# A change to a kernel

A Trainium2 kernel in raw Bass. Each change is traced through the code before it is run; then its result is given, and at the end why.

## The inputs

The reference program's inputs, by name, type and shape:

~~~text
x: float32 [3125, 256]
src: int32 [50000]
dst: int32 [50000]
edge_attr_16: float32 [50000, 16]
edge_weight: float32 [50000]
L0_gnn_weight_l: float32 [256, 256]
L0_gnn_bias_l: float32 [256]
L0_gnn_weight_r: float32 [256, 256]
L0_gnn_bias_r: float32 [256]
L0_ffn_gate_w: float32 [256, 8]
L0_ffn_gate_b: float32 [8]
L0_ffn_w1: float32 [8, 256, 1024]
L0_ffn_b1: float32 [8, 1024]
L0_ffn_w2: float32 [8, 1024, 256]
L0_ffn_b2: float32 [8, 256]
L1_gnn_W_l: float32 [256, 256]
L1_gnn_b_l: float32 [256]
L1_gnn_W_r: float32 [256, 256]
L1_gnn_b_r: float32 [256]
L1_gnn_W_e: float32 [16, 256]
L1_gnn_att: float32 [4, 64]
L1_gnn_W_res: float32 [256, 256]
L1_gnn_bias: float32 [256]
L1_ffn_gate_w: float32 [256, 8]
L1_ffn_gate_b: float32 [8]
L1_ffn_W1: float32 [8, 256, 512]
L1_ffn_b1: float32 [8, 512]
L1_ffn_W2: float32 [8, 512, 256]
L1_ffn_b2: float32 [8, 256]
~~~

## The kernel

This version passes the check below. Parts that the changes do not touch are left out, as marked.

~~~python
import math
from contextlib import ExitStack
import concourse.bass as bass
from concourse import mybir
F32 = mybir.dt.float32
BF16 = mybir.dt.bfloat16
I32 = mybir.dt.int32
ALU = mybir.AluOpType
ACT = mybir.ActivationFunctionType
AX = mybir.AxisListType
ENG = mybir.EngineType
P = 128
N = 3125
D = 256
NT = -(-N // P)
NPAD = NT * P
NLAST = N - (NT - 1) * P
E = 50000
EC = E // P
ETAIL = E - EC * P
COLS = EC + 1
SUB = 2
SUPER = SUB * P
U_NODE = 5
U_EDGE = 10
PACK, BITS = 5, 5
RUN_A, CHUNK_A, BATCH_A = 4, 15, 5
CHUNKS_A = EC // CHUNK_A + 1
BCOLS_A = 4
SLOTS_A = BCOLS_A * RUN_A
KCH_A = 8
KC_A = KCH_A * CHUNK_A
LOCAL_RUNS_A = BCOLS_A * P
PER_SUPER = SUPER // RUN_A
SUPERS = (E + CHUNKS_A * NT * (RUN_A - 1) + NT * (SUPER - RUN_A)) // SUPER
SUPER_ROWS = -(-SUPERS // 2) * 2 * SUPER
assert EC % CHUNK_A == 0 and SLOTS_A * P >= CHUNK_A * P + NT * (RUN_A - 1)
RUN = 8
CHUNK = 30
BATCH = 10
CHUNKS = EC // CHUNK
BCOLS = 4
SLOTS = BCOLS * RUN
LOCAL_BLOCKS = BCOLS * P
PER_BLOCK = P // RUN
U_CONV = 12
BLOCKS = -(-((E + CHUNKS * NT * (RUN - 1) + NT * (P - RUN)) // P) // U_CONV) * U_CONV
LANE_BITS = 12
PACK_E, BITS_E = 8, 3
PARTS_A = 6
ROOM_A = 8320
QUAD = 4
U_SEND = 8
assert LOCAL_BLOCKS * RUN >= (CHUNK + 1) * P + NT * (RUN - 1) - (P - ETAIL)
EPS = 1e-5
HEADS, HC = 4, 64
ED = 16
SLOPE = 0.2
REC_C = 4
STK = 6 * ED
A_SRC, A_LOC, A_STK = 0, 1, 2
A_ONE = A_STK + STK // 2
A_AUX = A_STK + 3 * ED // 2
REC_A = A_ONE + 1
WORDS_A = ED + 1
AUX = 1 + 3 * ED
ROW_L = D + HEADS
# ... lines 68 to 71 left out
FAR = 1.0e30
NO_EDGE = -1.0e4
BIGF = 3.4028234e38
def run_straight(n, unroll, lag, step, before=None):
    ctx = None
    for s in range(n + lag):
        if before and s % unroll == 0:
            ctx = before(s, ctx)
        step(s, s % unroll, s // unroll, ctx)
def run_steps(eng, n, unroll, lag, step, before=None, peel=1):
# ... lines 82 to 93 left out
def live(s, lag, n):
    return 0 <= s - lag < n if isinstance(s, int) else True
def wait(eng, sem, value):
    if not isinstance(value, int) or value > 0:
        eng.wait_ge(sem, value)
def packed(nc, words, n, bits, per, engine, largest):
    _, vals = nc.values_load_multi_w_load_instructions(
        words, engines=[engine], min_val=0, max_val=(1 << bits * per) - 1,
        skip_runtime_bounds_check_because="the words are packed of that many bits")
    def field(k):
        word, shift = vals[k // per], bits * (k % per)
        return ((word >> shift if shift else word) & ((1 << bits) - 1)).with_bounds(min_val=0, max_val=largest)
    return [field(k) for k in range(n)]
class Order:
    def __init__(self, eng, sem):
        self.eng, self.sem, self.n = eng, sem, 0
    def did(self, ins):
        ins.then_inc(self.sem, 1)
        self.n += 1
    def then(self):
        self.eng.wait_ge(self.sem, self.n)
def build(nc, a, out):
    keep = ExitStack()
    with keep:
        phase = {"sems": ExitStack(), "taken": [], "old": ExitStack(), "stale": []}
        def dma_sems(name, n):
            return [keep.enter_context(nc.semaphore(f"{name}{k}")) for k in range(n)]
        def sem(name):
            handle = phase["sems"].enter_context(nc.semaphore(name))
            phase["taken"].append(handle)
            return handle
        def next_phase():
            phase["old"].close()
            phase.update(old=phase["sems"], stale=phase["taken"], sems=ExitStack(), taken=[])
        def clear_stale(sp):
            for handle in phase["stale"]:
                sp.sem_clear(handle)
        def sb(name, shape, dt, ctx=keep):
            return ctx.enter_context(nc.sbuf_tensor(name, shape, dt))
        def dram(name, shape, dt=F32):
            return nc.dram_tensor(name, shape, dt, kind="Internal").ap()
# ... lines 135 to 169 left out
        K = dict(locals())
        with ExitStack() as sorting:
            T = sort_tensors(K, sorting)
# ... lines 173 to 202 left out
def sort_tensors(K, c):
    def t(name, shape, dt):
        return K["sb"]("s_" + name, shape, dt, c)
    return dict(
# ... lines 207 to 213 left out
        word_i=t("word_i", [P, 1], I32), high_i=t("high_i", [P, 1], I32),
        last_xt=t("last_xt", [P, 2, P], F32), w_r=t("w_r", [P, 2, D], F32))
def turned(K, T, s):
    if s == NT - 1:
        return T["last_xt"]
    return K["room_c"][:, s * D:(s + 1) * D].rearrange("p (k n) -> p k n", k=2)
# ... lines 220 to 239 left out
def prepare(nc, a, K, T):
    sem = K["sem"]
    with ExitStack() as c:
        used = [0]
        KCH = 4
        KC = KCH * CHUNK
        SPANS = [(k * KC, (k + 1) * KC) for k in range(CHUNKS // KCH)] + [(CHUNKS // KCH * KC, COLS)]
        HI, LO = 0, 32
        FIVE = NT // 5
        def t(name, shape, dt):
            words = math.prod(shape[1:])
            if used[0] + words > K["room_a"].shape[1]:
                return K["sb"]("p_" + name, shape, dt, c)
            used[0] += words
            v = K["room_a"][:, used[0] - words:used[0]].bitcast(dt)
            names = "a b c d"[0:2 * len(shape) - 3]
            sizes = dict(zip("abcd", shape[1:]))
            return v if len(shape) == 2 else v.rearrange(f"p ({names}) -> p {names}", **sizes)
# ... lines 258 to 282 left out
        HR = 3
# ... lines 284 to 294 left out
        FILL = BLOCKS // 8
        blank_c = t("blank_c", [P, FILL, REC_C], F32)
        w_r = T["w_r"]
        def xt(s):
            return turned(K, T, s)
        code_i, lane_i = t("code_i", [P, CHUNKS, SLOTS], I32), t("lane_i", [P, CHUNKS, SLOTS], I32)
        recs = t("recs", [P, CHUNKS, SLOTS, REC_C], F32)
# ... lines 302 to 306 left out
        NS = 3
        ps_s = [c.enter_context(nc.psum_tensor(f"p_ps_s{k}", [P, 512], F32)) for k in range(NS)]
        ps_t = c.enter_context(nc.psum_tensor("p_ps_t", [P, 2, P], F32))
        ps_h = [c.enter_context(nc.psum_tensor(f"p_ps_h{k}", [P, 2 * D], F32)) for k in range(2)]
        ps_g = [c.enter_context(nc.psum_tensor(f"p_ps_g{k}", [P, 512], F32)) for k in range(2)]
# ... lines 312 to 327 left out
        STARTS = [g * CHUNK for g in range(CHUNKS)] + [COLS]
        PER = CHUNK // BATCH
        BATCHES = [(g, STARTS[g] + k * BATCH, STARTS[g + 1] if k == PER - 1 else STARTS[g] + (k + 1) * BATCH)
                   for g in range(CHUNKS) for k in range(PER)]
        def node_of(k):
            s = k - k // 3 if k < len(BATCHES) else k - len(BATCHES) + NT + 1
            return s if k >= len(BATCHES) or k % 3 < 2 else None
        def main(v):
            return v[0:EC * P].rearrange("(p c) -> p c", c=EC)
        def tail(v):
            return v[EC * P:E].rearrange("(p o) -> p o", o=1)
        def of(tile, s):
            return tile[:, s, :]
        PIECES = [(0, 1)] + [(g, g + 2) for g in range(1, CHUNKS, 2)]
        def far(k):
            return k - (k + 1) // PER
        def near(k):
            return k % PER == PER - 1
        def piece_of(g):
            return next(n for n, (g0, g1) in enumerate(PIECES) if g0 <= g < g1)
        @block.sync
        def _(sp):
# ... lines 350 to 356 left out
            sp.dma_start(x[0:NLAST, NT - 1, :], a["x"][(NT - 1) * P:N, :]).then_inc(s_x, 16)
            for tile, name in ((w, "L0_gnn_weight_l"), (w_r, "L0_gnn_weight_r")):
                sp.dma_start(tile[:, :, :], a[name].rearrange("(k p) d -> p k d", p=P)).then_inc(s_w, 16)
            for k, name in enumerate(("L0_gnn_bias_l", "L0_gnn_bias_r")):
# ... lines 361 to 475 left out
            def apart(k):
                g, first, end = BATCHES[k]
                act.wait_ge(s_row, piece_of(g) + 1)
                wait(act, s_mm, k - HR + 1)
                for col in range(first, end):
                    ins = act.activation(hot_r[:, k % HR, col - first, :], K["iota_f"][:, :], ACT.Abs,
                                         bias=row_f[:, col:col + 1])
                ins.then_inc(s_far, 1)
            def equal(k):
                n = BATCHES[k][2] - BATCHES[k][1]
                act.wait_ge(s_far, far(k) + 1)
                act.activation(hot_r[:, k % HR, 0:n, :], hot_r[:, k % HR, 0:n, :], ACT.Relu, scale=-1.0, bias=1.0
                               ).then_inc(s_hr, 1)
# ... lines 489 to 513 left out
        def _(pe):
# ... lines 515 to 530 left out
            for b in range(NT):
                wait(pe, s_place, b - NS + 1)
                ps = ps_s[b % NS]
                pe.matmul(ps[:, 0:COLS], K["before_b"][:, :], of(onehot, b), start=True, stop=False)
                for k, (c0, c1) in enumerate(SPANS):
                    n = c1 - c0
                    pe.matmul(ps[:, c0:c1], by_col[0:n, k, b:b + 1].to_broadcast([n, P]),
                              upper[0:n, :] if n == KC else K["before_b"][0:n, 0:n], start=False, stop=False)
                pe.matmul(ps[:, 0:COLS], base_b[:, b:b + 1].to_broadcast([P, P]), wide[:, 0:COLS],
                          start=False, stop=True).then_inc(s_sum, 1)
            pe.wait_ge(s_w, 64)
# ... lines 542 to 572 left out
        def _(dve):
# ... lines 574 to 629 left out
            def own(first):
                return ident[:, first:first + CHUNKS].rearrange("p (g o) -> p g o", o=1).to_broadcast([P, CHUNKS, NT])
# ... lines 632 to 698 left out
            def decode(g):
                dve.wait_ge(s_code, g + 1)
                o.did(dve.tensor_scalar(of(lane_i, g), of(code_i, g), LANE_BITS, None, ALU.logical_shift_right))
                dve.tensor_scalar(recs[:, g, :, 0].bitcast(I32), of(code_i, g), (1 << LANE_BITS) - 1, None,
                                  ALU.bitwise_and).then_inc(s_recs, 1)
                o.then()
                dve.tensor_scalar(recs[:, g, :, 1], of(lane_i, g), -1.0, None, ALU.add).then_inc(s_recs, 1)
            dve.wait_ge(s_x, 32)
            for b in range(NT):
                dve.wait_ge(s_sum, b + 1)
                dve.tensor_tensor(of(cum, b), ps_s[b % NS][:, 0:COLS], of(onehot, b), ALU.mult).then_inc(s_place, 1)
                o.did(dve.bn_stats(of(stats, b), of(x, b)))
            o.then()
# ... lines 712 to 740 left out
                    def per_col(v):
                        return v.rearrange("p (k o) -> p k o", o=1)
                    def per_slot(v, width):
                        return v[:, 0:width].rearrange("p (o q) -> p o q", o=1).to_broadcast([P, n, width])
# ... lines 745 to 755 left out
def part_chunks(n):
    return range(n * BATCH_A, min((n + 1) * BATCH_A, CHUNKS_A))
def part_columns(g):
    return BCOLS_A if g < CHUNKS_A - 1 else 1
def part_sent(n):
    return 16 * sum(part_columns(g) for k in range(n % 2, n + 1, 2) for g in part_chunks(k))
def convolve(nc, a, K, T):
    sem = K["sem"]
    with ExitStack() as c:
        def t(name, shape, dt):
            return K["sb"]("c_" + name, shape, dt, c)
        U = U_CONV
        x = K["x"]
        RSLOTS = 3
        rec = t("rec", [P, RSLOTS, U, REC_C], F32)
        rows = K["room_a"][:, 0:U * D].rearrange("p (u d) -> p u d", d=D)
        hot = K["room_a"][:, U * D:U * (D + P)].rearrange("p (u n) -> p u n", n=P)
        NB, NS = 4, 4
        ps = [c.enter_context(nc.psum_tensor(f"c_ps{k}", [P, D], F32)) for k in range(NB)]
        ps_s = [c.enter_context(nc.psum_tensor(f"c_ps_s{k}", [P, 512], F32)) for k in range(NS)]
        s_rec = [sem(f"c_rec{k}") for k in range(RSLOTS)]
        s_rows = K["dma_sems"]("c_rows", U)
        s_hot, s_agg, s_add = (sem("c_" + n) for n in ("hot", "agg", "add"))
        s_dve, s_onehot, s_cnt, s_bycol, s_num, s_base, s_sum, s_place, s_row = (
            sem("c_" + n) for n in ("dve", "onehot", "cnt", "bycol", "num", "base", "sum", "place", "row"))
        s_far, s_hr, s_hf, s_mm, s_raw = (sem("c_" + n) for n in ("far", "hr", "hf", "mm", "raw"))
        s_word, s_room, s_attr, s_tab = (sem("c_" + n) for n in ("word", "room", "attr", "tab"))
        s_node, s_nadd = sem("c_node"), sem("c_nadd")
        LAG = 3
        WORDS = 40
        FIVE = NT // 5
        HI, LO = 0, 32
        SPANS = [(k * KC_A, (k + 1) * KC_A) for k in range(EC // KC_A)] + [(EC // KC_A * KC_A, COLS)]
        STARTS = [g * CHUNK_A for g in range(CHUNKS_A)] + [COLS]
        BATCHES = [(g, c0, min(c0 + BATCH_A, STARTS[g + 1]))
                   for g in range(CHUNKS_A) for c0 in range(STARTS[g], STARTS[g + 1], BATCH_A)]
        LAST_OF = {g: k for k, (g, _, _) in enumerate(BATCHES)}
        onehot = K["room_b"][:, 0:NT * COLS].rearrange("p (b c) -> p b c", b=NT)
        cum = T["cum"]
        flat_t, flat_c = (v[:, :, :].rearrange("p b c -> p (b c)") for v in (T["tot"], cum))
        attr = flat_t[:, 0:COLS * ED]
        GB = CHUNKS_A * NT
        def by_chunk(room, k):
            return room[:, k * GB:(k + 1) * GB].rearrange("p (g b) -> p g b", b=NT)
# ... lines 800 to 806 left out
        THIRD = CHUNKS_A // 3
        over = flat_c[:, NT * COLS - THIRD * BCOLS_A * NT:].rearrange("p (g j b) -> p g j b", j=BCOLS_A, b=NT)
        HR, HF = 3, 3
# ... lines 810 to 813 left out
        hot_q = flat_c[:, at_q:at_q + BATCH_A * SLOTS_A].rearrange("p (k q) -> p k q", q=SLOTS_A)
        attr_c = attr.rearrange("p (c e) -> p c e", e=ED)
        by_col = t("by_col", [P, len(SPANS), NT], BF16)
        base_f, base_b = t("base_f", [P, NT], F32), t("base_b", [P, NT], BF16)
        rows_of, wide = t("rows_of", [P, CHUNKS_A], F32), t("wide", [P, COLS], BF16)
        all_runs, until = t("all_runs", [P, NT], F32), t("until", [P, NT], F32)
        to_f = t("to_f", [P, CHUNKS_A, BCOLS_A], F32)
        row_f, slot_f, code = (t(n, [P, COLS], F32) for n in ("row_f", "slot_f", "code"))
        tail = t("tail", [P, 1], F32)
        IN_BANK = 512 // NT
        ps_col = ps_s[0][:, 0:len(SPANS) * NT].rearrange("p (k b) -> p k b", b=NT)
        ps_num = [ps_s[1][:, 0:IN_BANK * NT].rearrange("p (g b) -> p g b", b=NT),
                  ps_s[2][:, 0:(CHUNKS_A - IN_BANK) * NT].rearrange("p (g b) -> p g b", b=NT)]
        block = c.enter_context(nc.Block(no_gpsimd_drain=True))
        COUNT, NUM, SUMS, PERM = 10, 38, 58, 104
        NODE, EVERY = 117, 4
        def node_at(s):
            v, r = divmod(s - NODE, EVERY)
            return v if r == 0 and 0 <= v < NT else None
        def batch_at(s):
            k, r = divmod(s - PERM, 4)
            return (k, r) if 0 <= k < len(BATCHES) else (None, None)
        @block.sync
        def _(sp):
            for n in range(BLOCKS // U):
                wait(sp, s_hot, U * (n - RSLOTS + 1))
                wait(sp, s_rows[U - 1], 16 * (n - RSLOTS + 1))
                sp.dma_start(rec[:, n % RSLOTS, :, :], K["rec_c"][n * U * P:(n + 1) * U * P, :]
                             .rearrange("(k p) c -> p k c", p=P)).then_inc(s_rec[n % RSLOTS], 16)
                if n == RSLOTS - 1:
                    sp.wait_ge(s_room, 1)
# ... lines 845 to 854 left out
        def _(pool):
            for s in range(BLOCKS):
                n, k, u = s // U, s % U, s % U
                wait(pool, s_agg, s - U + 1)
                if k == 0:
                    pool.wait_ge(s_rec[n % RSLOTS], 16 * (n // RSLOTS) + 16)
                pool.nop(nofuse=True)
                pool.indirect_dma_start(rows[:, u, :], None, K["h_tab"],
                                        bass.IndirectOffsetOnAxis(ap=rec[:, n % RSLOTS, k, 0:1].bitcast(I32), axis=0)
                                        ).then_inc(s_rows[u], 16)
        @block.scalar
        def _(act):
# ... lines 867 to 871 left out
            def apart(k):
                _, first, end = BATCHES[k]
                wait(act, s_mm, k - HR + 1)
                for col in range(first, end):
                    ins = act.activation(hot_r[:, k % HR, col - first, :], K["iota_f"][:, :], ACT.Abs,
                                         bias=row_f[:, col:col + 1])
                ins.then_inc(s_far, 1)
            def equal(k):
                n = BATCHES[k][2] - BATCHES[k][1]
                act.wait_ge(s_far, k + 1)
                act.activation(hot_r[:, k % HR, 0:n, :], hot_r[:, k % HR, 0:n, :], ACT.Relu, scale=-1.0, bias=1.0
                               ).then_inc(s_hr, 1)
            act.wait_ge(s_row, 1)
            apart(0)
            for k in range(len(BATCHES) + 2):
                if k + 1 < len(BATCHES):
                    apart(k + 1)
                if k < len(BATCHES):
                    equal(k)
                for g in range(CHUNKS_A):
                    if LAST_OF[g] == k - 2:
                        act.wait_ge(s_mm, k - 1)
                        act.activation(K["sorted_a"][g], ps_s[g % 2][:, 0:SLOTS_A * WORDS_A], ACT.Copy).then_inc(s_raw, 1)
        @block.tensor
        def _(pe):
            for s in range(BLOCKS):
                u = s % U
                pe.wait_ge(s_hot, s + 1)
                pe.wait_ge(s_rows[u], 16 * (s // U) + 16)
                wait(pe, s_add, s - NB + 1)
                pe.matmul(ps[s % NB][:, :], hot[:, u, :], rows[:, u, :], start=True, stop=True).then_inc(s_agg, 1)
                if COUNT <= s < COUNT + NT:
                    b = s - COUNT
                    pe.wait_ge(s_onehot, b // FIVE + 1)
                    for k, (c0, c1) in enumerate(SPANS):
                        mm = pe.matmul(ps_col[0:c1 - c0, k, b:b + 1], onehot[:, b, c0:c1], K["ones_b"][:, 0:1],
                                       start=True, stop=True)
                    mm.then_inc(s_cnt, 1)
                if NUM <= s < NUM + 3:
                    pe.wait_ge(s_bycol, 2)
                    for g in range((s - NUM) * THIRD, (s - NUM + 1) * THIRD):
                        k, j = divmod(g, KCH_A)
                        n = SPANS[k][1] - SPANS[k][0]
                        mm = pe.matmul(ps_num[g // IN_BANK][:, g % IN_BANK, :],
                                       T["of_chunk_a"][0:n, j:j + 1].to_broadcast([n, P]), by_col[0:n, k, :],
                                       start=True, stop=True)
                    mm.then_inc(s_num, 1)
                if SUMS <= s < SUMS + NT:
                    b = s - SUMS
                    pe.wait_ge(s_base, 2)
                    wait(pe, s_place, b - NS + 1)
                    pe.matmul(ps_s[b % NS][:, 0:COLS], K["before_b"][:, :], onehot[:, b, :], start=True, stop=False)
                    for k, (c0, c1) in enumerate(SPANS):
                        n = c1 - c0
                        pe.matmul(ps_s[b % NS][:, c0:c1], by_col[0:n, k, b:b + 1].to_broadcast([n, P]),
                                  T["upper_a"][0:n, 0:n], start=False, stop=False)
                    pe.matmul(ps_s[b % NS][:, 0:COLS], base_b[:, b:b + 1].to_broadcast([P, P]), wide[:, :],
                              start=False, stop=True).then_inc(s_sum, 1)
                k, r = batch_at(s - 4)
                if k is not None:
                    g, first, end = BATCHES[k]
                    if r == 0:
                        pe.wait_ge(s_hr, k + 1)
                        pe.wait_ge(s_hf, k + 1)
                        if first == STARTS[g]:
                            pe.wait_ge(s_place, NT)
                            wait(pe, s_raw, g - 1)
                    for col in range(first + r, end if r == 3 else min(first + r + 1, end)):
                        mm = pe.matmul(ps_s[g % 2][:, 0:SLOTS_A * WORDS_A], hot_r[:, k % HR, col - first, :],
                                       hot_f[:, k % HF, col - first, :, :].rearrange("p q w -> p (q w)"),
                                       start=(col == STARTS[g]), stop=(col == STARTS[g + 1] - 1))
                        if col == end - 1:
                            mm.then_inc(s_mm, 1)
                v = node_at(s)
                if v is not None:
                    pe.wait_ge(s_place, NT)
                    wait(pe, s_nadd, v - 1)
                    for h in range(2):
                        mm = pe.matmul(ps_s[2 + v % 2][:, 0:D], turned(K, T, v)[:, h, :], T["w_r"][:, h, :],
                                       start=(h == 0), stop=(h == 1))
                    mm.then_inc(s_node, 1)
        @block.vector
        def _(dve):
            o = Order(dve, s_dve)
            bkt, key, dst = T["bkt_f"], T["key_i"], T["dst_i"]
            cnt, ends, shift, cnt_i = T["cnt"], T["ends"], T["shift"], T["cnt_i"]
            flat_gb, flat_bg = "p g b -> p (g b)", "p b g -> p (b g)"
            def own(first):
                return K["ident"][:, first:first + CHUNKS_A].rearrange("p (g o) -> p g o", o=1).to_broadcast(
                    [P, CHUNKS_A, NT])
            def keys(s):
                if s == 0:
                    dve.memset(attr[:, EC * ED:COLS * ED], 0.0).then_inc(s_room, 1)
                    o.did(dve.tensor_scalar(key[:, :], dst[:, :], 7, None, ALU.logical_shift_right))
                    o.then()
                if s == 1:
                    o.did(dve.tensor_copy(bkt[:, :], key[:, :]))
                    o.then()
                if s == 2:
                    o.did(dve.scalar_tensor_tensor(out=code[:, :], in0=bkt[:, :], scalar=-float(P),
                                                   in1=K["dst_f"][:, :], op0=ALU.mult, op1=ALU.add))
                    o.then()
                if s == 3:
                    o.did(dve.scalar_tensor_tensor(out=code[:, :], in0=code[:, :], scalar=float(1 << LANE_BITS),
                                                   in1=K["src_f"][:, :], op0=ALU.mult, op1=ALU.add))
                    o.then()
                if s == 5:
                    o.did(dve.tensor_scalar(code[:, :], code[:, :], float((1 << LANE_BITS) - NPAD), None, ALU.add))
                    o.did(dve.tensor_tensor(rows_of[:, :], K["ident"][:, HI:HI + CHUNKS_A], K["ident"][:, LO:LO + CHUNKS_A],
                                            ALU.add))
                    o.then()
                if s == 7:
                    o.did(dve.tensor_scalar(wide[:, 0:EC].rearrange("p (g c) -> p g c", c=CHUNK_A),
                                            rows_of[:, 0:CHUNKS_A - 1].rearrange("p (g o) -> p g o", o=1)
                                            .to_broadcast([P, CHUNKS_A - 1, CHUNK_A]), float(RUN_A), None, ALU.mult))
                    dve.tensor_scalar(wide[:, EC:COLS], rows_of[:, CHUNKS_A - 1:CHUNKS_A], float(RUN_A), None, ALU.mult
                                      ).then_inc(s_base, 1)
                if 4 <= s < 14 and s % 2 == 0:
                    k = (s - 4) // 2
                    some = slice(k * FIVE, (k + 1) * FIVE)
                    dve.tensor_tensor(onehot[:, some, :],
                                      T["iota_b"][:, some].rearrange("p (b o) -> p b o", o=1).to_broadcast([P, FIVE, COLS]),
                                      bkt[:, :].rearrange("p (o c) -> p o c", o=1).to_broadcast([P, FIVE, COLS]),
                                      ALU.is_equal).then_inc(s_onehot, 1)
# ... lines 996 to 1070 left out
                    def spread(v):
                        return v[:, some, :].rearrange("p g (o b) -> p g o b", o=1).to_broadcast([P, THIRD, BCOLS_A, NT])
# ... lines 1073 to 1087 left out
            def places(s):
                if SUMS + 2 <= s < SUMS + 2 + NT:
                    b = s - SUMS - 2
                    dve.wait_ge(s_sum, b + 1)
                    dve.tensor_tensor(cum[:, b, :], ps_s[b % NS][:, 0:COLS], onehot[:, b, :], ALU.mult
                                      ).then_inc(s_place, 1)
                at = s - SUMS - 2 - NT
# ... lines 1095 to 1153 left out
            for s in range(BLOCKS + LAG):
                if s < BLOCKS:
                    n, k, u = s // U, s % U, s % U
                    if s % WORDS == 0:
                        count = min(WORDS, BLOCKS - s)
                        vals = packed(nc, K["tab_c"][0:1, s // PACK:-(-(s + count) // PACK)], count, BITS, PACK, ENG.DVE,
                                      NT - 1)
                        known = {key: v for key, v in known.items() if key >= s - LAG}
                        known.update({s + key: v for key, v in enumerate(vals)})
                    wait(dve, s_agg, s - U + 1)
                    if k == 0:
                        dve.wait_ge(s_rec[n % RSLOTS], 16 * (n // RSLOTS) + 16)
                    dve.tensor_scalar(hot[:, u, :], K["iota_f"][:, :], rec[:, n % RSLOTS, k, 1:2],
                                      rec[:, n % RSLOTS, k, 2:3], ALU.is_equal, ALU.mult).then_inc(s_hot, 1)
                if s >= LAG:
                    v = s - LAG
                    dve.wait_ge(s_agg, v + 1)
                    wait(dve, s_add, v)
                    xb = x[:, bass.ds(known[v], 1), :].rearrange("p o d -> p (o d)")
                    dve.tensor_tensor(xb, xb, ps[v % NB][:, :], ALU.add).then_inc(s_add, 1)
                v = node_at(s - 2)
                if v is not None:
                    dve.wait_ge(s_node, v + 1)
                    dve.wait_ge(s_add, s - LAG + 1)
                    dve.tensor_tensor(x[:, v, :], x[:, v, :], ps_s[2 + v % 2][:, 0:D], ALU.add).then_inc(s_nadd, 1)
                    dve.wait_ge(s_nadd, v + 1)
                keys(s)
                counted(s)
                targets(s)
                places(s)
                sort(s)
            o.then()
def experts_top1(nc, a, K):
    sem = K["sem"]
    with ExitStack() as c:
        def t(name, shape, dt):
            return K["sb"]("m_" + name, shape, dt, c)
        U = U_SEND
        x, ident = K["x"], K["ident"]
        stats = K["stats_a"]
# ... lines 1194 to 1201 left out
        start = t("start", [P, EXP0], F32)
        hot = t("hot", [P, EXP0, NT], BF16)
        to_i = t("to_i", [P, U], I32)
        from_i = t("from_i", [P, NT], I32)
# ... lines 1206 to 1226 left out
        S_PART = BATCH_A * SLOTS_A
        stage = K["room_a"][:, 0:2 * S_PART * REC_A].rearrange("p (h s c) -> p h s c", h=2, c=REC_A)
        code_i, loc_i = t("code_i", [P, S_PART], I32), t("loc_i", [P, S_PART], I32)
        ps_x = c.enter_context(nc.psum_tensor("m_ps_x", [P, 2, CAPR], F32))
        ps_h = [c.enter_context(nc.psum_tensor(f"m_ps_h{k}", [P, CAPR], F32)) for k in range(2)]
        ps_y = [c.enter_context(nc.psum_tensor(f"m_ps_y{k}", [P, CAPR], F32)) for k in range(2)]
        ps_t = c.enter_context(nc.psum_tensor("m_ps_t", [P, EXP0 * NT], F32))
        ps_l = c.enter_context(nc.psum_tensor("m_ps_l", [P, EXP0 * NT], F32))
        s_small, s_const = sem("m_small"), sem("m_const")
        s_dve, s_var, s_std, s_xn, s_xt, s_xtc, s_lp, s_lg = (
            sem("m_" + n) for n in ("dve", "var", "std", "xn", "xt", "xtc", "lp", "lg"))
        s_b2, s_rows, s_val, s_lt, s_back = (sem("m_" + n) for n in ("b2", "rows", "val", "lt", "back"))
        s_shift, s_exp, s_hot, s_rank, s_b1, s_b1t = (
            sem("m_" + n) for n in ("shift", "exp", "hot", "rank", "b1", "b1t"))
        s_to = sem("m_to")
        s_sent = K["dma_sems"]("m_sent", U)
# ... lines 1243 to 1248 left out
        CT = 5
        s_got = K["dma_sems"]("m_got", NT // CT)
        NQ, NF = CAPR // P, F0 // P
        QUADS = [range(t0, min(t0 + QUAD, NT)) for t0 in range(0, NT, QUAD)]
# ... lines 1253 to 1324 left out
            def inputs(s):
                for k in range(2):
                    act.wait_ge(s_xp, 2 * s + k + 1)
                    wait(act, s_hp, NF * s)
                    act.activation(xint[:, k, :], ps_x[:, k, :], ACT.Copy).then_inc(s_xc, 1)
# ... lines 1330 to 1352 left out
        def _(pe):
# ... lines 1354 to 1382 left out
            flat = "p e t -> p (e t)"
            pe.matmul(ps_l[:, :], K["before_b"][:, :], hot[:, :, :].rearrange(flat), start=True, stop=True
                      ).then_inc(s_rank, 1)
            pe.matmul(ps_y[1][:, 0:EXP0 * NT], K["ones_b"][:, :], hot[:, :, :].rearrange(flat), start=True, stop=True
                      ).then_inc(s_rank, 1)
            pe.wait_ge(s_b1t, 1)
            pe.wait_ge(s_lg, 2)
            def inputs(s):
                pe.wait_ge(s_xin[s % 2], 16 * (s // 2) + 16)
                for k in range(2):
                    wait(pe, s_xc, 2 * s - 1 + k)
                    for q in range(NQ):
                        mm = pe.transpose(ps_x[:, k, q * P:(q + 1) * P], xin[:, s % 2, q, k * P:(k + 1) * P], ident[:, :])
                    mm.then_inc(s_xp, 1)
# ... lines 1397 to 1420 left out
        def _(dve):
            o = Order(dve, s_dve)
            def row(tile, s):
                return tile[:, bass.ds(s, 1), :].rearrange("p o d -> p (o d)")
# ... lines 1425 to 1431 left out
            def normal(s):
                return dve.tensor_scalar(xn[:, s % U, :], x[:, s, :], mean[:, s:s + 1], rstd[:, s:s + 1],
                                         ALU.subtract, ALU.mult)
# ... lines 1435 to 1451 left out
            def per_token(v):
                return v.rearrange("p (t o) -> p t o", o=1).to_broadcast([P, NT, EXP0])
# ... lines 1454 to 1470 left out
            o.then()
            dve.tensor_tensor(hot[:, :, :].rearrange("p e t -> p t e"), lg[:, :, :], per_token(valid[:, :]), ALU.mult
                              ).then_inc(s_hot, 1)
            dve.wait_ge(s_rank, 2)
# ... lines 1475 to 1490 left out
            o.then()
            o.did(dve.tensor_tensor(tot[:, :, :], tot[:, :, :], hot[:, :, :], ALU.mult))
            o.then()
            o.did(dve.tensor_reduce(pos[:, :], tot[:, :, :].rearrange("p e t -> p t e"), AX.X, ALU.add))
# ... lines 1495 to 1536 left out
                def spread(v, k):
                    return v.rearrange("p s (o e) -> p s o e", o=1).to_broadcast([P, m, k, ED])
# ... lines 1539 to 1572 left out
    def t(name, shape, dt):
        return K["sb"]("g_" + name, shape, dt, c)
# ... lines 1575 to 1584 left out
def attend_prepare(nc, a, K, A):
    sem = K["sem"]
    with ExitStack() as c:
        def t(name, shape, dt):
            return K["sb"]("q_" + name, shape, dt, c)
        U = U_NODE
# ... lines 1591 to 1593 left out
        WC, LIN = 3 * D + 2 * HEADS, 3 * D
# ... lines 1595 to 1609 left out
        ps_t = c.enter_context(nc.psum_tensor("q_ps_t", [P, 2, P], F32))
        banks = [[c.enter_context(nc.psum_tensor(f"q_ps_{n}{k}", [P, 512], F32)) for k in range(3)] for n in "ar"]
# ... lines 1612 to 1627 left out
            def store(s, u, i, _):
                sp.wait_ge(s_lin, 2 * s + 2)
                sp.wait_ge(s_out, 3 * s + 3)
                sp.wait_ge(s_both, s + 1)
                sp.dma_start(K["xl_tab"][bass.ds(s * P, P), :], xlo[:, u, :]).then_inc(s_st[u], 16)
                sp.dma_start(K["xrr_tab"][bass.ds(s * P, P), :], xrr[:, u, :]).then_inc(s_st[u], 16)
# ... lines 1634 to 1641 left out
        def _(pool):
            pool.memset(A["att_d"][:, :, :], 0.0).then_inc(s_zero, 1)
            pool.iota(pid[:, :], pattern=[[0, 1]], base=0, channel_multiplier=1,
                      allow_small_or_imprecise_dtypes=True).then_inc(s_pid, 1)
            pool.memset(A["mrun"][:, :, :], -FAR).then_inc(s_pid, 1)
            pool.memset(none[:, 0:D], 0.0).then_inc(s_none, 1)
            pool.memset(none[:, D:ROW_L], NO_EDGE).then_inc(s_none, 1)
# ... lines 1649 to 1681 left out
        def _(pe):
            pe.wait_ge(s_wlin, 1)
            def node(s, u, i, _):
# ... lines 1685 to 1690 left out
                if live(s, 1, NT):
                    r, v = s - 1, (u - 1) % U
                    pe.wait_ge(s_xtc, r + 1)
                    wait(pe, s_lin, 2 * r - 2)
                    for ps, c0, c1 in ((ps_a[v], 0, 2 * D), (ps_r[v], 2 * D, WC)):
                        for k in range(2):
                            mm = pe.matmul(ps[:, 0:c1 - c0], xt[:, v, k, :], w[:, k, c0:c1],
                                           start=(k == 0), stop=(k == 1))
                    mm.then_inc(s_p, 1)
# ... lines 1700 to 1703 left out
            def row(tile, s):
                return tile[:, bass.ds(s, 1), :].rearrange("p o d -> p (o d)")
# ... lines 1706 to 1788 left out
def attend(nc, K, A):
    sem = K["sem"]
    with ExitStack() as c:
        def t(name, shape, dt):
            return K["sb"]("l_" + name, shape, dt, c)
        U = U_EDGE
        ident = K["ident"]
        ra = t("ra", [P, U, SUB, REC_A], F32)
        rows = t("rows", [P, U, SUB, ROW_L], F32)
        hot = t("hot", [P, U, SUB, P], F32)
        hot_b = t("hot_b", [P, U, SUPER], BF16)
        pen = t("pen", [P, U, SUPER], F32)
# ... lines 1801 to 1808 left out
        AGW = HEADS * (HC + 1)
        val = t("val", [P, 2, SUB, HEADS, HC + 1], F32)
        pen_b = t("pen_b", [P, 1], F32)
        bank_t = c.enter_context(nc.psum_tensor("l_bank_t", [P, 512], F32))
        ps_hot = bank_t[:, 0:P].bitcast(BF16)
        ps_stk = bank_t[0:STK, P:2 * P].bitcast(BF16)
        bank_l = c.enter_context(nc.psum_tensor("l_bank_l", [P, 512], F32))
        ps_lg = bank_l[:, 0:SUB * HEADS].rearrange("p (j h) -> p j h", j=SUB)
        ps_z = [c.enter_context(nc.psum_tensor(f"l_ps_z{k}", [P, 2, SUPER], F32)) for k in range(2)]
        ps_lb = c.enter_context(nc.psum_tensor("l_ps_lb", [P, HEADS, SUPER], F32))
        ps_ag = [c.enter_context(nc.psum_tensor(f"l_ps_ag{k}", [P, 512], F32)) for k in range(2)]
        ps_md = [ps[:, AGW + AUX:AGW + AUX + SUB * HEADS].rearrange("p (j h) -> p j h", j=SUB) for ps in ps_ag]
        s_ra = [sem(f"l_ra{k}") for k in range(U)]
        s_rows = K["dma_sems"]("l_rows", U)
        names = ("hot stk_ps hot_c stk_c z rz lg ls lb tm mn mr ml dm mst c md arg a val1 val ag sc acc pb"
                 ).split()
        S = {n: sem("l_" + n) for n in names}
        LAST = 5
        WORDS = 40
        block = c.enter_context(nc.Block(no_gpsimd_drain=True))
        def buckets(engine):
            def before(s, known):
                known = dict(known or {})
                if s % WORDS == 0 and s < SUPERS:
                    n = min(WORDS, SUPERS - s)
                    word = s // PACK
                    vals = packed(nc, K["tab_a"][0:1, word:word - (-n // PACK)], n, BITS, PACK, engine, NT - 1)
                    known = {k: v for k, v in known.items() if k >= s - LAST}
                    known.update({s + k: v for k, v in enumerate(vals)})
                return known
            return before
        def early(engine, value):
            return engine.snap(engine.to_reg(value), min_val=0, max_val=NT - 1)
        def uppers(v):
            return v.bitcast(BF16).rearrange("p (n two) -> p n two", two=2)[:, :, 1]
        @block.sync
        def _(sp):
            def load(s, u, i, _):
                wait(sp, S["ag"], s - U + 1)
                sp.nop(nofuse=True)
                sp.dma_start(ra[:, u, :, :], K["rec_a"][bass.ds(s * SUPER, SUPER), :]
                             .rearrange("(j p) c -> p j c", p=P)).then_inc(s_ra[u], 16)
            run_straight(SUPERS, U, 0, load)
            K["clear_stale"](sp)
        @block.gpsimd
        def _(pool):
            pool.memset(pen_b[:, :], -FAR).then_inc(S["pb"], 1)
            def gather(s, u, i, _):
                wait(pool, S["val"], s - U + 1)
                wait(pool, S["val1"], s - U + 1)
                pool.wait_ge(s_ra[u], 16 * i + 16)
                pool.nop(nofuse=True)
                for j in range(SUB):
                    pool.indirect_dma_start(rows[:, u, j, :], None, K["xl_tab"],
                                            bass.IndirectOffsetOnAxis(ap=ra[:, u, j, A_SRC:A_SRC + 1].bitcast(I32),
                                                                      axis=0)).then_inc(s_rows[u], 16)
            run_straight(SUPERS, U, 0, gather)
        @block.scalar
        def _(act):
            act.preload_act_table(ACT.Exp)
            act.wait_ge(S["pb"], 1)
            def step(s, u, i, ctx):
# ... lines 1871 to 1889 left out
                if live(s, 4, SUPERS):
# ... lines 1891 to 1896 left out
                    for h in range(HEADS):
                        ins = act.activation(val[:, v % 2, last, h, 0:HC], rows[:, v, last, h * HC:(h + 1) * HC],
                                             ACT.Copy, scale=val[:, v % 2, last, h, HC:HC + 1])
                    ins.then_inc(S["val1"], 1)
# ... lines 1901 to 1912 left out
        def _(pe):
            def step(s, u, i, ctx):
# ... lines 1915 to 1924 left out
                if live(s, 5, SUPERS):
# ... lines 1926 to 1930 left out
                    for j in range(SUB):
                        pe.matmul(ag[:, 0:AGW], hot[:, v, j, :], val[:, v % 2, j, :, :].rearrange("p h c -> p (h c)"),
                                  start=(j == 0), stop=(j == SUB - 1))
                    for j in range(SUB):
                        mm = pe.matmul(ag[:, AGW:AGW + AUX], uppers(hot[:, v, j, :]),
                                       ra[:, v, j, A_AUX:REC_A].bitcast(BF16)[:, 0:AUX],
                                       start=(j == 0), stop=(j == SUB - 1))
                    mm.then_inc(S["ag"], 1)
                if live(s, 1, SUPERS):
# ... lines 1940 to 1945 left out
                    for k in range(2):
                        z, cols = ps_z[v % 2][:, k, :], slice(k * P, (k + 1) * P)
                        for j in range(SUB):
                            pe.matmul(z[:, j * P:(j + 1) * P], rows[:, v, j, cols], ident[:, :],
                                      is_transpose=True, start=(j == 0), stop=False)
                        pe.matmul(z, A["we_s"][:, cols], stk[:, v, :], start=False, stop=False)
# ... lines 1952 to 1964 left out
                if live(s, 0, SUPERS):
                    pe.wait_ge(S["hot"], s + 1)
                    wait(pe, S["hot_c"], 2 * s)
                    wait(pe, S["stk_c"], s)
                    for j in range(SUB):
                        pe.transpose(ps_hot[:, j * P:(j + 1) * P], uppers(hot[:, u, j, :]), K["ident_b"][:, :])
                    for j in range(SUB):
                        mm = pe.transpose(ps_stk[:, j * P:(j + 1) * P], ra[:, u, j, A_STK:A_ONE].bitcast(BF16),
# ... lines 1973 to 1985 left out
        def _(dve):
            def step(s, u, i, ctx):
# ... lines 1988 to 2001 left out
                if live(s, 2, SUPERS):
                    r, v = s - 2, (u - 2) % U
                    dve.wait_ge(S["lg"], r + 1)
                    dve.tensor_tensor(ls[:, v, :, :], ps_lg, rows[:, v, :, D:ROW_L], ALU.add).then_inc(S["ls"], 1)
                if live(s, 0, SUPERS):
                    dve.wait_ge(s_ra[u], 16 * i + 16)
                    dve.tensor_tensor(hot[:, u, :, :],
                                      K["iota_f"][:, :].rearrange("p (o n) -> p o n", o=1).to_broadcast([P, SUB, P]),
                                      ra[:, u, :, A_LOC:A_LOC + 1].to_broadcast([P, SUB, P]), ALU.is_equal
                                      ).then_inc(S["hot"], 1)
                if on3:
                    dve.wait_ge(S["tm"], 4 * r3 + 4)
# ... lines 2014 to 2039 left out
def attend_finish(nc, a, K, A):
    sem = K["sem"]
    with ExitStack() as c:
        def t(name, shape, dt):
            return K["sb"]("f_" + name, shape, dt, c)
        x, ident = K["x"], K["ident"]
        CT = 5
        NC = NT // CT
        AGW = HEADS * (HC + 1)
# ... lines 2049 to 2057 left out
        BY_ACT = 2
        PER = 4
        GROUPS_T = [list(range(k, min(k + PER, NT))) for k in range(0, NT, PER)]
        PAIRS = [list(range(c0 + k, min(c0 + k + 2, c0 + CT))) for c0 in range(0, NT, CT) for k in range(0, CT, 2)]
        NPC = len(PAIRS) // NC
        ps_la = [c.enter_context(nc.psum_tensor(f"f_ps_la{k}", [ED, PER, P], F32)) for k in range(3)]
        ps_lin = c.enter_context(nc.psum_tensor("f_ps_lin", [P, NT, HEADS], F32))
        ps_z = [c.enter_context(nc.psum_tensor(f"f_ps_z{k}", [P, 2, D], F32)) for k in range(4)]
# ... lines 2066 to 2070 left out
        def tiles(k):
            return slice(k * CT, (k + 1) * CT)
        @block.sync
        def _(sp):
            for k in range(NC):
                rows = slice(k * CT * P, (k + 1) * CT * P)
                sp.dma_start(xl[:, tiles(k), :], K["xl_tab"][rows, :].rearrange("(t p) d -> p t d", p=P)
                             ).then_inc(s_in[k], 16)
                sp.dma_start(xrr[:, tiles(k), :], K["xrr_tab"][rows, :].rearrange("(t p) d -> p t d", p=P)
                             ).then_inc(s_in[k], 16)
            K["clear_stale"](sp)
# ... lines 2082 to 2129 left out
            def by_head(v):
                return v.rearrange("p t (h c) -> p t h c", h=HEADS)
            def spread(v, n):
                return v.rearrange("p t (h o) -> p t h o", o=1).to_broadcast([P, CT, HEADS, n])
# ... lines 2134 to 2211 left out
def experts_top2(nc, a, K, out):
    sem = K["sem"]
    with ExitStack() as c:
        def t(name, shape, dt):
            return K["sb"]("e_" + name, shape, dt, c)
        x, ident = K["x"], K["ident"]
        NF = F1 // P
        CT = 5
        NB = NT // CT
        XR, YR = 8, 6
# ... lines 2222 to 2232 left out
        hot = t("hot", [P, EXP1, NT], BF16)
# ... lines 2234 to 2258 left out
        ps_t = c.enter_context(nc.psum_tensor("e_ps_t", [P, 2, P], F32))
        ps_l = c.enter_context(nc.psum_tensor("e_ps_l", [P, 512], F32))
        ps_h = [c.enter_context(nc.psum_tensor(f"e_ps_h{k}", [P, F1], F32)) for k in range(2)]
        ps_ht = [c.enter_context(nc.psum_tensor(f"e_ps_ht{k}", [P, NF, P], F32)) for k in range(2)]
        ps_y = [c.enter_context(nc.psum_tensor(f"e_ps_y{k}", [P, 512], F32)) for k in range(2)]
# ... lines 2264 to 2273 left out
        QUADS = [range(t0, min(t0 + QUAD, NT)) for t0 in range(0, NT, QUAD)]
# ... lines 2275 to 2279 left out
        def experts_of(engine):
            return packed(nc, tab[0:1, :], NTOP2, BITS_E, PACK_E, engine, EXP1 - 1)
        def results(g):
            return got[0][:, g * CT:(g + 1) * CT] if g < 3 else got[1][:, (g - 3) * CT:(g - 2) * CT]
        @block.sync
        def _(sp):
# ... lines 2286 to 2298 left out
            for g in range(NB):
                t0, t1 = g * CT, min(g * CT + CT, NT - 1)
                sp.dma_start(results(g)[:, 0:t1 - t0, :, :],
                             y_rows[t0 * P:t1 * P, :, :].rearrange("(t p) k d -> p t k d", p=P)).then_inc(s_got[g], 16)
            sp.dma_start(results(NB - 1)[0:NLAST, CT - 1, :, :], y_rows[(NT - 1) * P:N, :, :]).then_inc(s_got[NB - 1], 16)
            for g in range(NB):
                t0, t1 = g * CT, min(g * CT + CT, NT - 1)
                sp.wait_ge(s_sum, (g + 1) * CT)
                sp.dma_start(out[t0 * P:t1 * P, :].rearrange("(t p) d -> p t d", p=P), x[:, t0:t1, :]).then_inc(s_out, 16)
            sp.dma_start(out[(NT - 1) * P:N, :], x[0:NLAST, NT - 1, :]).then_inc(s_out, 16)
            sp.wait_ge(s_out, 16 * (NB + 1))
        @block.gpsimd
        def _(pool):
# ... lines 2312 to 2321 left out
            LAG = XR + 4
# ... lines 2323 to 2355 left out
        def _(pe):
# ... lines 2357 to 2385 left out
            pe.matmul(ps_t[:, :, :].rearrange("p k n -> p (k n)")[:, 0:EXP1 * NT], K["before_b"][:, :],
                      hot[:, :, :].rearrange(flat), start=True, stop=True).then_inc(s_rank, 1)
            pe.matmul(ps_y[0][:, 0:EXP1 * NT], K["ones_b"][:, :], hot[:, :, :].rearrange(flat), start=True, stop=True
                      ).then_inc(s_rank, 1)
# ... lines 2390 to 2432 left out
        def _(dve):
# ... lines 2434 to 2447 left out
            def per_token(v):
                return v.rearrange("p (t o) -> p t o", o=1).to_broadcast([P, NT, EXP1])
            def per_expert(v):
                return v.rearrange("p (e o) -> p e o", o=1).to_broadcast([P, EXP1, NT])
# ... lines 2452 to 2459 left out
            dve.wait_ge(s_const, 4)
            def first_of_largest(hot):
                o.did(dve.tensor_reduce(tmp[:, :], lg[:, :, :], AX.X, ALU.max))
                o.then()
                o.did(dve.tensor_tensor(hot[:, :, :], lg[:, :, :], per_token(tmp[:, :]), ALU.is_equal))
                o.then()
                o.did(dve.tensor_tensor(hot[:, :, :], hot[:, :, :], revb, ALU.mult))
                o.then()
                o.did(dve.tensor_reduce(best[:, :], hot[:, :, :], AX.X, ALU.max))
                o.then()
                o.did(dve.tensor_tensor(hot[:, :, :], hot[:, :, :], per_token(best[:, :]), ALU.is_equal))
                o.then()
# ... lines 2472 to 2517 left out
            for k, one in enumerate((one1, one2)):
# ... lines 2519 to 2521 left out
                o.then()
            def pairs(v):
                return v[:, :, :].rearrange("p t k -> p (t k)")
            o.did(dve.tensor_tensor(place[:, :, :], place[:, :, :], away[:, :].rearrange("p (t o) -> p t o", o=1)
# ... lines 2526 to 2535 left out
            def spread(v, g, n):
                return pairs(v)[:, g * 2 * CT:(g + 1) * 2 * CT].rearrange("p (k o) -> p k o", o=1).to_broadcast([P, 2 * CT, n])
            def numbers(v, n):
                return v[:, 0:n].rearrange("p (o n) -> p o n", o=1).to_broadcast([P, 2 * CT, n])
# ... lines 2540 to 2547 left out
            o.did(dve.tensor_tensor(cmp[:, :, :], iota_t[:, :].rearrange("p (s o) -> p s o", o=1)
                                    .to_broadcast([P, NTOP2, EXP1]),
                                    ends[:, :].rearrange("p (o e) -> p o e", o=1).to_broadcast([P, NTOP2, EXP1]),
                                    ALU.is_ge))
            dve.wait_ge(s_code, NB)
            dve.tensor_copy(found[:, :], ps_found).then_inc(s_found, 1)
            dve.wait_ge(s_found, 1)
# ... lines 2555 to 2613 left out
            for s in range(NT):
                g, j = divmod(s, CT)
                rows = slice(0, NLAST if s == NT - 1 else P)
                if j == 0:
                    dve.wait_ge(s_got[g], 32 if g == NB - 1 else 16)
                for k, count in enumerate((s_one, s_sum)):
                    if k:
# ... lines 2621 to 2624 left out
_INS = ["x", "src", "dst", "edge_attr_16", "edge_weight", "L0_gnn_weight_l", "L0_gnn_bias_l", "L0_gnn_weight_r",
# ... lines 2626 to 2628 left out
def kernel(**inputs):
# ... lines 2630 to 2634 left out
    for name in _INS:
        arrays["in_" + name] = np.ascontiguousarray(inputs[name])
        args[name] = nc.dram_tensor("in_" + name, arrays["in_" + name].shape,
                                    mybir.dt.from_np(arrays["in_" + name].dtype), kind="ExternalInput").ap()
    out = nc.dram_tensor("out_0", (N, D), F32, kind="ExternalOutput").ap()
# ... lines 2640 to 2643 left out
~~~

## The check

Each version is built for the chip and then run in the instruction-level simulator with its race detector on. The run must end, and the outputs must be finite and agree with the reference within bounds. A version can fail by a data race, a semaphore race, a deadlock, NaN or inf, wrong values, a read of memory that it has not written, or a refusal by the build. The simulator fills memory that was never written with NaN and refuses most reads of bytes that still belong to an earlier tile.

## Change 1, to the kernel above

~~~diff
--- before.py
+++ after.py
@@ -770,8 +770,9 @@
         rec = t("rec", [P, RSLOTS, U, REC_C], F32)
         rows = K["room_a"][:, 0:U * D].rearrange("p (u d) -> p u d", d=D)
         hot = K["room_a"][:, U * D:U * (D + P)].rearrange("p (u n) -> p u n", n=P)
-        NB, NS = 4, 4
-        ps = [c.enter_context(nc.psum_tensor(f"c_ps{k}", [P, D], F32)) for k in range(NB)]
+        NB, NS = 8, 4
+        pairs = [c.enter_context(nc.psum_tensor(f"c_ps{k}", [P, 2, D], F32)) for k in range(NB // 2)]
+        ps = [pairs[k // 2][:, k % 2, :] for k in range(NB)]
         ps_s = [c.enter_context(nc.psum_tensor(f"c_ps_s{k}", [P, 512], F32)) for k in range(NS)]
         s_rec = [sem(f"c_rec{k}") for k in range(RSLOTS)]
         s_rows = K["dma_sems"]("c_rows", U)
@@ -781,7 +782,8 @@
         s_far, s_hr, s_hf, s_mm, s_raw = (sem("c_" + n) for n in ("far", "hr", "hf", "mm", "raw"))
         s_word, s_room, s_attr, s_tab = (sem("c_" + n) for n in ("word", "room", "attr", "tab"))
         s_node, s_nadd = sem("c_node"), sem("c_nadd")
-        LAG = 3
+        LAG = 6
+        NODE_LAG = 5
         WORDS = 40
         FIVE = NT // 5
         HI, LO = 0, 32
@@ -899,7 +901,7 @@
                 pe.wait_ge(s_hot, s + 1)
                 pe.wait_ge(s_rows[u], 16 * (s // U) + 16)
                 wait(pe, s_add, s - NB + 1)
-                pe.matmul(ps[s % NB][:, :], hot[:, u, :], rows[:, u, :], start=True, stop=True).then_inc(s_agg, 1)
+                pe.matmul(ps[s % NB], hot[:, u, :], rows[:, u, :], start=True, stop=True).then_inc(s_agg, 1)
                 if COUNT <= s < COUNT + NT:
                     b = s - COUNT
                     pe.wait_ge(s_onehot, b // FIVE + 1)
@@ -1170,8 +1172,8 @@
                     dve.wait_ge(s_agg, v + 1)
                     wait(dve, s_add, v)
                     xb = x[:, bass.ds(known[v], 1), :].rearrange("p o d -> p (o d)")
-                    dve.tensor_tensor(xb, xb, ps[v % NB][:, :], ALU.add).then_inc(s_add, 1)
-                v = node_at(s - 2)
+                    dve.tensor_tensor(xb, xb, ps[v % NB], ALU.add).then_inc(s_add, 1)
+                v = node_at(s - NODE_LAG)
                 if v is not None:
                     dve.wait_ge(s_node, v + 1)
                     dve.wait_ge(s_add, s - LAG + 1)
~~~

### Trace

1. The diff, hunk by hunk, all in `convolve`.
- Hunk 1: `NB` goes from 4 to 8. Four PSUM tensors `pairs` of shape [P, 2, D] fp32 replace four of [P, D]; `ps[k]` is `pairs[k // 2][:, k % 2, :]`.
- Hunk 2: `LAG` goes from 3 to 6, and `NODE_LAG = 5` is new. `LAG` feeds the DVE loop bound, the `known` filter and the `s_add` waits.
- Hunk 3: the PE block matmul writes `ps[s % NB]`; its wait `wait(pe, s_add, s - NB + 1)` becomes `s - 7`.
- Hunk 4: the DVE add reads `ps[v % NB]` with `v = s - 6`; the node add moves from `node_at(s - 2)` to `node_at(s - 5)`, touching `ps_s[2 + v % 2]`, `s_node`, `s_add`, `s_nadd`.

2. PSUM space. One pair is 2 × 256 × 4 = 2048 bytes per partition, one bank's worth. Each `ps_s` is 512 × 4 = 2048 bytes. The total is 4 × 2048 + 4 × 2048 = 16384 bytes, exactly the 8 banks. With every tensor a full bank, the only fitting layout gives each its own bank. So `ps[0]` and `ps[1]` share a bank, as do 2/3, 4/5 and 6/7. The matmul output is 256 columns inside one bank, and the DVE add has one PSUM input. Nothing here calls for a refusal.

3. Written-bits. Each block matmul has `start=True, stop=True`. The Trainium skill, "PSUM — Partial Sum Buffer", says a first matmul clears bits over the whole bank but leaves the data. The neighbour half keeps its values, and no accumulation group is open in it. Each `ps[v % 8]` is written by matmul v before `dve.wait_ge(s_agg, v + 1)` lets it be read. Values are intact on this count.

4. Reuse of one slot. Matmul s overwrites the slot of block s − 8 and waits for `s_add >= s - 7`, meaning adds 0 to s − 8 are complete. For s = 8 the wait is 1, add 0 has read `ps[0]`. The same-bytes hazard is closed by `wait(pe, s_add, s - NB + 1)`.

5. Are PE and DVE kept off one bank at the same time? The same page states that two engines on one bank and quadrant collide even at disjoint columns, and that PSUM must be guarded by bank, not by address. All these accesses span 128 partitions. There are two pairings: even s against add s − 7 (previous round, other half), and odd s against add s − 1 (same round, other half).

6. Pairing odd s with add s − 1, first trip. Matmul 1 writes `ps[1]`, add 0 reads `ps[0]`. Add 0 is issued in DVE step 6 and waits only on `s_agg >= 1`. Before it, `wait(dve, s_agg, s - U + 1)` with U = 12 gives −5 at step 6 and is skipped. Matmul 1 waits on `s_hot >= 2`, on `s_rows[1]`, and on `s_add >= -6`, skipped. No printed line makes add 0 wait for matmul 1 or the reverse. If the gather into `rows[:, 1, :]` lands just after matmul 0 ends, matmul 1 runs while add 0 reads the bank. The pair is unordered.

7. Pairing even s with add s − 7. Matmul 8 writes `pairs[0][:, 0, :]`. It waits on `s_hot >= 9`, `s_rows[8] >= 16`, `s_add >= 1`. Add 1 reads `pairs[0][:, 1, :]` in DVE step 7. The hot write of step 8, which raises `s_hot` to 9, is issued after add 1 on the DVE queue, so matmul 8 begins after add 1 has at least started. `s_hot` counts completion of the hot write; no wait in front of that write names `s_add >= 2`. The next such wait, `wait(dve, s_add, v)` with v = 2, stands after the hot write in step 8. But add 1 completes before the hot write of step 8 on the in-order DVE queue, so the `s_hot` wait closes this pairing.

8. Middle and last trips of the odd pairing. BLOCKS: 50000 + 13 × 25 × 7 + 25 × 120 = 55275, // 128 = 431, rounded up to 432. At step 100, v = 94: the DVE knows `s_agg >= 89` from the hot wait and `s_agg >= 95` from the add's wait, so matmuls 0 to 94 are complete. Matmul 95 needs `s_hot >= 96` (step 95), `s_add >= 88` and its rows, all available earlier. It writes `ps[7]` while add 94 reads `ps[6]`, both `pairs[3]`. Matmul 95 follows 94 directly on PE unless extra work lies between, and add 94 is released by 94's completion, so whenever the DVE runs ahead and stalls on `s_agg` the two start together. At step 436, add 430 reads `ps[6]` against matmul 431 into `ps[7]`, equally unordered. The fault recurs at every even v.

9. Node add with the new lag. PE step 117 + 4v waits `s_nadd >= v - 1`, the add of node v − 2, issued in DVE step 117 + 4(v − 2) + 5 = 114 + 4v. That step needs `s_agg >= 109 + 4v` and `s_node >= v - 1`, both from earlier PE steps. No cycle forms. The last node add is at step 117 + 96 + 5 = 218, inside the loop. Nodes alternate `ps_s[2]` and `ps_s[3]`, and the `s_nadd` wait frees the bank. `dve.wait_ge(s_add, s - LAG + 1)` equals v + 1 for the add just issued in that step, so writes to `x` stay ordered.

10. Deadlock in the main ring. PE step s needs the hot of DVE step s, which needs `s_agg >= s - 11` and the adds of earlier steps, up to `s_agg >= s - 6`. PE step s needs add s − 8, issued in DVE step s − 2. Every wait points backwards. The printed `places` wait, `s_sum >= b + 1` at DVE step 60 + b, is met by PE step 58 + b, whose `s_hot` came two steps before. `counted`, `targets`, `sort` and the rest of `places` are left out or partly left out.

11. The `known` table. At s = 40 keys >= 34 are kept, and the add of that step uses v = 34. Reloads fall on multiples of 40 below 432, the last at 400 with 32 values, covering v up to 431. Up to 46 values are live instead of 43; the Trainium skill does not say what register limit applies.

12. Weighing. Space, bits, slot reuse and liveness close. What stays open is the shared bank: add v for even v is unordered with matmul v + 1 into the other half, from the first add on, by the absence of any ordering wait on every schedule. The forecast is a PSUM bank conflict reported as a data race. A pass would need the detector to go by bytes alone.

Verdict before the run: it fails with a data race (chance of passing: 14 in 100).

### Result

The version failed with a data race.

~~~text
PsumBankConflict: PSUM bank conflict (core 0): DVE READ(c_ps0) and the earlier PE WRITE(c_ps0) both use PSUM bank 0, partitions 0-31, and nothing orders them: the earlier instruction is PE instruction #756 and engine DVE is only synchronized with PE instructions through #755.
Prior Instruction I-5766 :  PE Matmult wait:S[c_rows1]>=16 out=[dt.float32@c_ps0_set+256:[[512, 128], [1, 256]]] in=[dt.float32@room_a_set+256:[[8320, 128], [1, 256]], dt.float32@room_a_set+3200:[[8320, 128], [1, 128]]] start_tensor_calc=True stop_tensor_calc=True tile_size=(128, 128) tile_position=(0, 0)  update:S[c_agg]++1
Current Instruction I-8572 : DVE TensorTensor out=[dt.float32@x_sb_set:R[DVE_tmp_8579][[6400, 128], [1, 256]]] in=[dt.float32@x_sb_set:R[DVE_tmp_8579][[6400, 128], [1, 256]], dt.float32@c_ps0_set:[[512, 128], [1, 256]]] op=AluOpType.add  update:S[c_add]++1
~~~

## Trying a fix

Step 6 found it: I-8572 is add 0 reading half 0 of c_ps0, I-5766 is matmul 1 (S[c_rows1], offset 256), PE #756 against known #755. The `s_agg` wait before the reads needs a pair bound; the patch also gives one, for step 7's pairing, to the `s_add` wait before the bank is rewritten.

~~~diff
--- before.py
+++ after.py
@@ -901,5 +901,5 @@
                 pe.wait_ge(s_hot, s + 1)
                 pe.wait_ge(s_rows[u], 16 * (s // U) + 16)
-                wait(pe, s_add, s - NB + 1)
+                wait(pe, s_add, s - NB + 2 - s % 2)
                 pe.matmul(ps[s % NB], hot[:, u, :], rows[:, u, :], start=True, stop=True).then_inc(s_agg, 1)
                 if COUNT <= s < COUNT + NT:
@@ -1170,5 +1170,5 @@
                 if s >= LAG:
                     v = s - LAG
-                    dve.wait_ge(s_agg, v + 1)
+                    dve.wait_ge(s_agg, v + 2 - v % 2)
                     wait(dve, s_add, v)
                     xb = x[:, bass.ds(known[v], 1), :].rearrange("p o d -> p (o d)")
~~~

Even matmul s now waits for adds through s - 7, and PE order carries that to matmul s + 1; even add v waits for matmul v + 1. Both pairings are then closed. `BLOCKS` is 432, so add 430 asks for 432 and gets it. Matmul v + 1 needs the hot write of step v + 1, before DVE step v + 6, so no printed cycle forms. Left-out waits and a hidden fault from the moved node add remain the risk. Chance of passing: 88 in 100.

The patched version passed the check.

The run confirms that the pair bounds satisfy the check with all eight slots, `LAG = 6` and the moved node add kept; the patched version was not run on a chip. It cures the fault without extra order: each bound covers the other half of one bank. It gives up the overlap of add v with matmul v + 1 for even v. The `s_add` hunk was not tested alone. No other printed place needs the same mending.

## Why change 1 failed

The rule comes from the Trainium skill, "PSUM — Partial Sum Buffer": two engines must be ordered by bank and quadrant, even at disjoint columns. By that page a chip is harmed whenever the two overlap, with a collision error and mostly wrong data read (not run on a chip). Before the change each slot was its own `psum_tensor`, likely a bank each (the allocator is not printed), so waits that count by slot guarded whole banks.

The trace in hindsight. Step 6 decided it. Step 8 overstates with "The fault recurs at every even v". In `places`, `dve.wait_ge(s_sum, b + 1)` at DVE step 60 + b covers PE step 58 + b, and matmuls complete in order, so even v from 56 to 80 are ordered after matmul v + 1. Step 12 repeats the overstatement when it calls add v unordered "for even v" from the first add on. Steps 8 and 10 rested partly on left-out lines. The first result settles step 12's doubt, since the detector goes by bank, and step 11's, since the build accepted the live values. The patched version ran to its end with the longer lags, which bears out step 9 and shows no deadlock even with tighter waits. Step 7's pairing was ordered before the patch too: add s - 7 stands before the hot write of step s on the DVE queue, and even matmul s waits for that write's `s_hot`.

To carry over. When a change packs two slots of a PSUM ring into one bank, check each access by one engine against the accesses by any other engine to the other half in the same quadrants, starting with the first trip. Waits that count by slot do not by themselves order them.
